# A change to a kernel

A Trainium2 kernel in raw Bass. Each change is traced through the code before it is run; then its result is given, and at the end why.

## The inputs

From the reference program:

~~~python
kernel_name = 'mk_adaln_ffn_d1_seqx_r2_4aee00'
~~~

The reference program's inputs, by name, type and shape:

~~~text
x: float32 [4, 1024, 1024]
fside_BxSxS_0: float32 [4, 1024, 1024]
cond_512: float32 [4, 256]
L0_cond_w: float32 [1024]
L0_cond_u: float32 [1024]
L0_ffn_w_r: float32 [1024]
L0_ffn_b_r: float32 []
L0_ffn_w1: float32 [1024, 4096]
L0_ffn_b1: float32 [4096]
L0_ffn_w2: float32 [4096, 1024]
L0_ffn_b2: float32 [1024]
~~~

## The kernel

This version passes the check below. Parts that the changes do not touch are left out, as marked.

~~~python
# ... lines 1 to 5 stand in the diff
FP32R = mybir.dt.float32r
FP16 = mybir.dt.float16
INT32 = mybir.dt.int32
UINT32 = mybir.dt.uint32
ALU = mybir.AluOpType
ACT = mybir.ActivationFunctionType
AXIS_X = mybir.AxisListType.X
P = 128
E30 = float(np.exp(np.float32(30.0)))
DEN_FLOOR = 1e-8
PERIOD = 6
FIRST = 1
def timetable(n_tiles, n_blocks):
# ... lines 19 to 29 stand in the diff
        slots[base + 5] += [("divide_b", i), ("keep", i)]
    end = FIRST + PERIOD * n_tiles
    slots[end] += [("score_part", n_tiles - 1), ("score", 0)]
    slots[end + 1] += [("score_rows", 0), ("rank_a", 0)]
    slots[end + 2] += [("rank_b", 0)]
    slots[end + 3] += [("one_hot", 0)]
    slots[end + 4] += [("choose", 0), ("fetch", 0)]
    for j in range(n_blocks):
# ... lines 38 to 54 stand in the diff
    return steps
def wkv_ffn(nc, x, kv, cond, w, u, w_r, b_r, w1, b1, w2, b2, y_rows, out):
    B, T, C = x.shape
    F = w1.shape[1]
    K = T // 2
    NT, NC, NB = T // P, C // P, K // P
    LOT = 1024
    LT = LOT // P
    UNITS = 2 * LT * (F // LOT)
    assert (NT, NC, NB, LT, UNITS) == (8, 8, 4, 8, 64)
    TILES = B * NC
    RING = 4
    LEAD = RING - 1
    STEPS = timetable(NC, NB)
# ... lines 69 to 71 left out
    UNIT_CREDIT, HID_CREDIT, ACC_CREDIT, OUT_CREDIT = 1, 2, 2, 1
    with ExitStack() as ctx:
        def sb(name, shape, dtype=FP32):
            return ctx.enter_context(nc.sbuf_tensor(name, shape, dtype))
        def ps(name, shape):
            return ctx.enter_context(nc.psum_tensor(name, shape, FP32))
        def sem(name):
            return ctx.enter_context(nc.semaphore(name))
        w_raw = sb("w_raw", [P, 2, LT, 2 * P])
        w_hi = [sb(f"w_hi{k}", [P, LT, P], FP32R) for k in range(RING)]
        w_lo = [sb(f"w_lo{k}", [P, LT, P], FP32R) for k in range(RING)]
        x_hi = sb("x_hi", [P, NC, K], FP32R)
        x_lo = sb("x_lo", [P, NC, K], FP32R)
        h_hi = sb("h_hi", [P, LT, K], FP32R)
        h_lo = sb("h_lo", [P, LT, K], FP32R)
# ... lines 87 to 104 stand in the diff
        tok_i = gate[:, K:K + NT].bitcast(INT32)
        slot_id = sb("slot_id", [P, K], FP16)
        tok_id = sb("tok_id", [P, NT], FP16)
# ... lines 108 to 114 stand in the diff
        dec_w = sb("dec_w", [P, NC])
        tf = sb("tf", [P, B])
        dec_f = sb("dec_f", [P, B])
        inv_c = sb("inv_c", [P, B])
        dec = sb("dec", [P, NC])
        inv_c_now = sb("inv_c_now", [P, 1])
        parts = sb("parts", [P, NT, NC])
        score = sb("score", [P, 2, NT])
        counts = sb("counts", [P, NT, 3])
        rank = sb("rank", [P, NT])
        row_base = sb("row_base", [P, 1])
        idx_y = sb("idx_y", [P, NB], UINT32)
        idx_next = sb("idx_next", [P, NB], UINT32)
        idx_now = sb("idx_now", [P, NB], UINT32)
        bank = [ps(f"bank{k}", [P, K]) for k in range(2)]
        kT = ps("kT", [P, T])
        denT = ps("denT", [P, T])
        numT = ps("numT", [P, T])
        chosen = numT[:, 0:NB]
# ... lines 134 to 137 left out
        const_dve = sem("const_dve")
        raw_loaded = [sem(f"raw_loaded{k}") for k in range(2)]
        hi_split = sem("hi_split")
        lo_split = sem("lo_split")
        unit_done = sem("unit_done")
# ... lines 143 to 149 stand in the diff
        x_copied = sem("x_copied")
        keys_done = sem("keys_done")
        exp_done = sem("exp_done")
        gate_exp = sem("gate_exp")
        ek_done = sem("ek_done")
        ekv_done = sem("ekv_done")
        gate_done = sem("gate_done")
        decay_set = sem("decay_set")
        den_step = sem("den_step")
        den_done = sem("den_done")
        num_step = sem("num_step")
        num_done = sem("num_done")
        denT_done = sem("denT_done")
        numT_done = sem("numT_done")
        rec_step = sem("rec_step")
        y_done = sem("y_done")
        y_stored = sem("y_stored")
        yw_done = sem("yw_done")
        part_done = sem("part_done")
        score_step = sem("score_step")
        score_rows_done = sem("score_rows_done")
        count_step = sem("count_step")
        hot_step = sem("hot_step")
# ... lines 173 to 175 left out
        row_fetched = [sem(f"row_fetched{j}") for j in range(NB)]
# ... lines 177 to 179 left out
        x_row_loaded = [sem(f"x_row_loaded{j}") for j in range(NB)]
        outT_done = sem("outT_done")
        out_done = sem("out_done")
        scattered = sem("scattered")
        pool_passed = sem("pool_passed")
        def wait(eng, semaphore, count):
            if not (isinstance(count, int) and count <= 0):
# ... lines 187 to 192 stand in the diff
        def _(sp):
            for k, vec in enumerate((w, u, b2)):
                sp.dma_start(vec_rows[k * NC:(k + 1) * NC, :], vec.rearrange("(t p) -> t p", p=P)).then_inc(const_loaded, 16)
            sp.dma_start(vec_rows[3 * NC:NV, :], b1.rearrange("(t p) -> t p", p=P)).then_inc(const_loaded, 16)
            sp.dma_start(cond_all, cond.partition_broadcast(P)).then_inc(const_loaded, 16)
            sp.dma_start(wr_row[:], w_r.partition_broadcast(P)).then_inc(const_loaded, 16)
            sp.dma_start(br_col[:], b_r.partition_broadcast(P)).then_inc(const_loaded, 16)
            def met():
                sp.wait_ge(const_loaded, 16 * 7)
            def load_weights(b, pair):
                lot, r = divmod(2 * pair, 2 * LT)
                if r < LT:
                    src = w1[:, lot * LOT + r * P:lot * LOT + (r + 2) * P]
                else:
                    src = w2[lot * LOT:(lot + 1) * LOT, (r - LT) * P:(r - LT + 2) * P]
                wait(sp, lo_split, UNITS * b + 2 * pair - 2)
                sp.dma_start(w_raw[:, pair % 2], src.rearrange("(k p) n -> p k n", p=P)).then_inc(raw_loaded[pair % 2], 16)
            def front_step(step, i, fb):
                n = NC * fb + i
                cs = slice(i * P, (i + 1) * P)
# ... lines 213 to 226 stand in the diff
                        for j in range(NB):
# ... lines 228 to 234 stand in the diff
            def kv_b(fb):
                return of_batch(kv.rearrange("b t c -> (b t) c"), fb)
            def x_b(fb):
# ... lines 238 to 248 stand in the diff
                        if pair < UNITS // 2:
                            load_weights(b, pair)
                        else:
                            load_weights(b + 1, pair - UNITS // 2)
                    if front:
                        for step, i in STEPS[s]:
                            front_step(step, i, b + 1)
            with sp.Fori(0, B - 1) as b:
                batch(b, True)
            batch(B - 1, False)
            sp.wait_ge(scattered, 16 * NB * B)
            sp.wait_ge(x_copied, 16 * TILES)
            sp.wait_ge(y_stored, 16 * TILES)
        @block.tensor
        def _(pe):
            pe.sem_inc(unit_done, UNIT_CREDIT)
            pe.sem_inc(outT_done, OUT_CREDIT)
            pe.wait_ge(const_loaded, 16 * 7)
            pe.wait_ge(const_pool, 2)
            nc.tensor.transpose(kT[:, 0:NV], vec_rows, ident[0:NV, 0:NV]).then_inc(const_pe, 1)
            def turn(dst, src, count, ready):
# ... lines 270 to 277 stand in the diff
                    if i == 0 and not isinstance(fb, int):
# ... lines 279 to 291 stand in the diff
                elif step == "choose":
                    pe.wait_ge(hot_step, 9 * fb + 9)
                    for j in range(NB):
                        for t in range(NT):
                            last = nc.tensor.matmul(chosen[:, j:j + 1], one_hot[:, t, j * P:(j + 1) * P],
                                                    tok_id[:, t:t + 1], start=(t == 0), stop=(t == NT - 1))
                    last.then_inc(chosen_done, 1)
                elif step == "take_rows":
                    pe.wait_ge(row_fetched[i], 16 * (fb + 1))
                    if i == 0:
                        pe.wait_ge(exp_done, 3 * NC * (fb + 1))
                    elif i == 1:
                        pe.wait_ge(idx_step, 3 * fb + 2)
                    else:
                        pe.wait_ge(x_split, NB * fb + i - 1)
                    turn(kT if i % 2 == 0 else numT, lambda k: quad[:, i, k * P:(k + 1) * P], NC, rowT_done)
            for step, i in PROLOGUE:
                front_step(step, i, 0)
            def unit(b, s):
                lot, r = divmod(s, 2 * LT)
                hidden = LT * (F // LOT) * b + LT * lot
                k_hi, k_lo = w_hi[s % RING], w_lo[s % RING]
                if r < 2:
                    pe.wait_ge(acc_done, ACC_CREDIT + hidden - 1 + r)
                elif r < LT + 2:
                    pe.wait_ge(gelu_done, hidden + r - 1)
                else:
                    pe.wait_ge(acc_done, ACC_CREDIT + hidden + r - LT - 1)
                if s == 0:
                    pe.wait_ge(x_split, NB * (b + 1))
                pe.wait_ge(lo_split, UNITS * b + s + 1)
                m_hi, m_lo = (x_hi, x_lo) if r < LT else (h_hi, h_lo)
                for k in range(LT):
# ... lines 325 to 328 left out
                    last = nc.tensor.matmul(bank[s % 2][:], k_lo[:, k, :], m_hi[:, k, :], start=False, stop=(k == LT - 1))
                last.then_inc(unit_done, 1)
            def output_back(b, front):
                pe.wait_ge(acc_done, ACC_CREDIT + LT * (F // LOT) * (b + 1))
                if front:
                    pe.wait_ge(x_split, NB * (b + 2))
                for j in range(NB):
                    if j == 3:
                        pe.wait_ge(out_done, OUT_CREDIT + NB * b + 1)
# ... lines 338 to 349 left out
        def _(act):
            act.wait_ge(const_dve, 1)
            nc.scalar.activation(dec_w[:], w_col, ACT.Exp).then_inc(const_act, 1)
            act.wait_ge(const_act, 1)
            nc.scalar.activation(dec_w[:], dec_w[:], ACT.Exp, scale=-1.0).then_inc(const_act, 1)
            act.wait_ge(const_dve, 2)
            nc.scalar.activation(tf[:], tf[:], ACT.Exp, scale=-1.0).then_inc(const_act, 1)
            def split_hi(b, s):
                pair = s // 2
                wait(act, unit_done, UNIT_CREDIT + UNITS * b + s - LEAD)
                act.wait_ge(raw_loaded[pair % 2], 16 * (UNITS // 4 * b + pair // 2 + 1))
                nc.scalar.activation(w_hi[s % RING][:], w_raw[:, pair % 2, :, (s % 2) * P:(s % 2 + 1) * P],
# ... lines 362 to 382 stand in the diff
                    src = kT if i % 2 == 0 else numT
                    nc.scalar.activation(x_hi[:, :, i * P:(i + 1) * P], src[:].rearrange("p (c r) -> p c r", r=P),
# ... lines 385 to 393 stand in the diff
                    if s + LEAD < UNITS:
                        split_hi(b, s + LEAD)
                    elif front:
                        split_hi(b + 1, s + LEAD - UNITS)
                    if r < LT:
                        m = LT * (F // LOT) * b + LT * lot + r
                        act.wait_ge(unit_done, UNIT_CREDIT + UNITS * b + s + 1)
                        act.wait_ge(hid_done, HID_CREDIT + m - 1)
                        nc.scalar.activation(h_raw[:, r % 2, :], bank[s % 2][:], ACT.Gelu_apprx_tanh,
                                             bias=b1_col[:, LT * lot + r:LT * lot + r + 1]).then_inc(gelu_done, 1)
                    if front:
                        for step, i in STEPS[s]:
                            front_step(step, i, b + 1)
# ... lines 407 to 410 left out
        def _(dve):
            dve.sem_inc(hid_done, HID_CREDIT)
            dve.sem_inc(acc_done, ACC_CREDIT)
            dve.sem_inc(out_done, OUT_CREDIT)
            dve.wait_ge(const_pe, 1)
            nc.vector.tensor_copy(cols[:], kT[:, 0:NV]).then_inc(const_dve, 1)
            nc.vector.tensor_reduce(tf[:], cond_all, AXIS_X, ALU.add).then_inc(const_dve, 1)
            dve.wait_ge(const_act, 3)
            nc.vector.tensor_scalar(tf[:], tf[:], 1.0, None, ALU.add).then_inc(const_dve, 1)
            dve.wait_ge(const_dve, 3)
            nc.vector.reciprocal(tf[:], tf[:]).then_inc(const_dve, 1)
            dve.wait_ge(const_dve, 4)
            nc.vector.tensor_scalar(dec_f[:], tf[:], 0.5, 0.5, ALU.mult, ALU.add).then_inc(const_dve, 1)
# ... lines 424 to 437 stand in the diff
                done = RANK_OPS * fb + (3 * tiles[0] - 1 if tiles[0] else 0)
                for t in tiles:
# ... lines 440 to 457 stand in the diff
                        nc.vector.tensor_scalar(inv_c_now[:], inv_c[:, bass.ds(fb, 1)], 1.0, None,
                                                ALU.mult).then_inc(decay_set, 1)
# ... lines 460 to 506 stand in the diff
                    nc.vector.tensor_reduce(score[:, 0, :], parts[:], AXIS_X, ALU.add).then_inc(score_step, 1)
                    dve.wait_ge(score_step, 3 * fb + 1)
                    nc.vector.tensor_scalar(score[:, 1, :], score[:, 0, :], br_col[:, 0:1], None,
                                            ALU.add).then_inc(score_step, 1)
                    dve.wait_ge(score_step, 3 * fb + 2)
                    dve.wait_ge(numT_done, NC * (fb + 1))
                    nc.vector.tensor_copy(nf[:].rearrange("p (t c) -> p t c", c=P),
                                          score[:, 1, :].unsqueeze(2).to_broadcast([P, NT, P])).then_inc(score_step, 1)
                elif step == "rank_a":
                    dve.wait_ge(score_rows_done, fb + 1)
                    rank_tiles(fb, range(0, NT // 2))
                elif step == "rank_b":
                    rank_tiles(fb, range(NT // 2, NT))
                elif step == "one_hot":
                    dve.wait_ge(count_step, RANK_OPS * (fb + 1))
                    nc.vector.tensor_reduce(rank[:], counts[:], AXIS_X, ALU.add).then_inc(hot_step, 1)
                    dve.wait_ge(hot_step, 9 * fb + 1)
                    dve.wait_ge(y_stored, 16 * NC * (fb + 1))
                    for t in range(NT):
                        nc.vector.tensor_scalar(one_hot[:, t, :], slot_id[:], rank[:, t:t + 1], None,
                                                ALU.is_equal).then_inc(hot_step, 1)
                elif step == "choose":
                    dve.wait_ge(chosen_done, fb + 1)
                    wait(dve, idx_copied, fb)
                    nc.vector.tensor_copy(idx_y[:], chosen).then_inc(idx_step, 1)
                    nc.vector.tensor_scalar(idx_next[:], chosen, row_base[:, 0:1], None, ALU.add).then_inc(idx_step, 1)
                    dve.wait_ge(idx_step, 3 * fb + 2)
                    nc.vector.tensor_scalar(row_base[:], row_base[:], float(T), None, ALU.add).then_inc(idx_step, 1)
                elif step == "take_rows":
                    dve.wait_ge(x_hi_done, NB * fb + i + 1)
                    src = kT if i % 2 == 0 else numT
                    rows = slice(i * P, (i + 1) * P)
                    nc.vector.tensor_tensor(x_lo[:, :, rows], src[:].rearrange("p (c r) -> p c r", r=P),
# ... lines 540 to 545 stand in the diff
                    if r < LT:
                        m = LT * (F // LOT) * b + LT * lot + r
                        dve.wait_ge(gelu_done, m + 1)
                        nc.vector.tensor_copy(h_hi[:, r, :], h_raw[:, r % 2, :]).then_inc(hid_hi_done, 1)
                        dve.wait_ge(hid_hi_done, m + 1)
                        nc.vector.tensor_tensor(h_lo[:, r, :], h_raw[:, r % 2, :], h_hi[:, r, :].bitcast(FP32),
# ... lines 552 to 561 stand in the diff
                for j in range(NB):
                    dve.wait_ge(outT_done, OUT_CREDIT + NB * b + j + 1)
                    dve.wait_ge(x_row_loaded[j], 16 * (b + 1))
                    nc.vector.tensor_tensor(x_row[:, j, :], (denT, kT, numT, denT)[j][:], x_row[:, j, :],
                                            ALU.add).then_inc(out_done, 1)
            with dve.Fori(0, B - 1) as b:
                batch(b, True)
            batch(B - 1, False)
        @block.gpsimd
        def _(pool):
            nc.gpsimd.memset(ident[:], 0.0).then_inc(const_pool, 1)
            pool.wait_ge(const_pool, 1)
            nc.gpsimd.affine_select(out=ident[:], in_=ident[:], compare_op=ALU.not_equal, fill=1.0, base=0,
                                    pattern=[[-1, P]], channel_multiplier=1).then_inc(const_pool, 1)
            nc.gpsimd.memset(before[:], 1.0).then_inc(const_pool, 1)
            nc.gpsimd.iota(iota_i, pattern=[[1, K]], base=0, channel_multiplier=0).then_inc(const_pool, 1)
            nc.gpsimd.iota(tok_i, pattern=[[P, NT]], base=0, channel_multiplier=1).then_inc(const_pool, 1)
            pool.wait_ge(const_pool, 3)
            nc.gpsimd.affine_select(out=before[:], in_=before[:], compare_op=ALU.is_gt, fill=0.0, base=0,
                                    pattern=[[-1, P]], channel_multiplier=1).then_inc(const_pool, 1)
            def passed():
                pool.sem_inc(pool_passed, 1)
            def split_lo(b, s):
                pair = s // 2
                pool.wait_ge(hi_split, UNITS * b + s + 1)
                nc.gpsimd.tensor_tensor(w_lo[s % RING][:], w_raw[:, pair % 2, :, (s % 2) * P:(s % 2 + 1) * P],
# ... lines 588 to 614 stand in the diff
                            out=quad[:, j, :], out_offset=None, in_=y_rows,
                            in_offset=bass.IndirectOffsetOnAxis(ap=idx_y[:, j:j + 1], axis=0),
                        ).then_inc(row_fetched[j], 16)
            def fetch_x_rows(fb):
                wait(pool, scattered, 16 * NB * fb)
                pool.wait_ge(idx_step, 3 * fb + 2)
                passed()
                nc.gpsimd.tensor_copy(idx_now[:], idx_next[:]).then_inc(idx_copied, 1)
                pool.wait_ge(idx_copied, fb + 1)
                passed()
                for j in range(NB):
                    nc.gpsimd.indirect_dma_start(
                        out=x_row[:, j, :], out_offset=None, in_=x_rows,
                        in_offset=bass.IndirectOffsetOnAxis(ap=idx_now[:, j:j + 1], axis=0),
                    ).then_inc(x_row_loaded[j], 16)
            def store_rows(b):
                for j in range(NB):
                    pool.wait_ge(out_done, OUT_CREDIT + NB * b + j + 1)
                    pool.wait_ge(x_copied, 16 * NC * (b + 1))
                    passed()
                    nc.gpsimd.indirect_dma_start(
                        out=out_rows, out_offset=bass.IndirectOffsetOnAxis(ap=idx_now[:, j:j + 1], axis=0),
# ... lines 637 to 665 stand in the diff
_INS = ["x", "fside_BxSxS_0", "cond_512", "L0_cond_w", "L0_cond_u", "L0_ffn_w_r", "L0_ffn_b_r",
        "L0_ffn_w1", "L0_ffn_b1", "L0_ffn_w2", "L0_ffn_b2"]
def kernel(**inputs):
    import numpy as _np
    import concourse.bacc as _bacc
    from concourse import mybir as _mybir
    from concourse.bass_utils import run_bass_kernel_spmd as _run
    nc = _bacc.Bacc("TRN2", target_bir_lowering=False, num_devices=1, dynamic_dma_scratch_size=4096)
    arrays, args = {}, []
    for name in _INS:
# ... lines 676 to 679 left out
        args.append(nc.dram_tensor(f"in_{name}", a.shape, _mybir.dt.from_np(a.dtype), kind="ExternalInput").ap())
    B, T, C = arrays["in_x"].shape
# ... lines 682 to 686 left out
~~~

## The check

Each version is built for the chip and then run in the instruction-level simulator with its race detector on. The run must end, and the outputs must be finite and agree with the reference within bounds. A version can fail by a data race, a semaphore race, a deadlock, NaN or inf, wrong values, a read of memory that it has not written, or a refusal by the build. The simulator fills memory that was never written with NaN and refuses most reads of bytes that still belong to an earlier tile. The race detector takes semaphore waits and drains, with what follows from them, as order. Queue order serves between TensorE's matmuls and transposes, except in the row-tile case below; on another engine it does not order a compute instruction's write after an earlier compute instruction's read, whatever the distance. It also counts as data races, when nothing orders them, two engines on one PSUM bank and 32-partition quadrant, reads included; two matmuls from different row tiles of one tiling mode into one bank and quadrant; and two Pool instructions in which different Q7 cores both read or both write the same 16 partitions, the cores being counted from each operand's start partition. A wait on an engine's compute instruction covers its earlier compute instructions. Most reads of SBUF or PSUM bytes last written under another tensor's name are refused, padding included.

## Change 1, to the kernel above

~~~diff
--- before.py
+++ after.py
@@ -1,5 +1,6 @@
 import numpy as np
 from contextlib import ExitStack
+from types import SimpleNamespace
 import concourse.bass as bass
 from concourse import mybir
 FP32 = mybir.dt.float32
@@ -19,11 +20,12 @@
     slots = [[] for _ in range(64)]
     for i in range(n_tiles):
         base = FIRST + PERIOD * i
-        slots[base - 3 if i else 0].append(("load", i))
+        if i:
+            slots[base - 3].append(("load", i))
         slots[base] += [("keys", i), ("weigh", i)]
         if i:
             slots[base].append(("score_part", i - 1))
-        slots[base + 1].append(("den_scans", i))
+        slots[base + 1] += [("clamp", i), ("den_scans", i)]
         slots[base + 2].append(("num_scans", i))
         slots[base + 3] += [("num_sum", i), ("den_back", i)]
         slots[base + 4] += [("num_back", i), ("divide_a", i)]
@@ -38,17 +40,19 @@
         slots[56 + j].append(("take_rows", j))
     return slots
 def prologue_steps(n_tiles, n_blocks):
-    steps = [("load", 0), ("keys", 0)]
+    steps = [("load", 0), ("load", 1), ("keys", 0), ("weigh", 0), ("clamp", 0)]
     for i in range(n_tiles):
         if i + 1 < n_tiles:
-            steps.append(("load", i + 1))
-        steps.append(("weigh", i))
+            steps += [("keys", i + 1), ("weigh", i + 1)]
+        if i + 2 < n_tiles:
+            steps.append(("load", i + 2))
+        steps += [("den_scans", i), ("den_back", i)]
         if i + 1 < n_tiles:
-            steps.append(("keys", i + 1))
-        steps.append(("den_scans", i))
+            steps.append(("clamp", i + 1))
+        steps += [(s, i) for s in ("num_scans", "num_back", "divide_a", "divide_b")]
         if i:
             steps.append(("score_part", i - 1))
-        steps += [(s, i) for s in ("den_back", "num_scans", "num_sum", "num_back", "divide_a", "divide_b", "keep")]
+        steps.append(("keep", i))
     steps.append(("score_part", n_tiles - 1))
     steps += [(s, 0) for s in ("score", "score_rows", "rank_a", "rank_b", "one_hot", "choose", "fetch")]
     steps += [("take_rows", j) for j in range(n_blocks)]
@@ -87,18 +91,25 @@
         h_raw = sb("h_raw", [P, 2, K])
         acc = sb("acc", [P, NC, K])
         x_row = sb("x_row", [P, NB, C])
-        kv_in = sb("kv_in", [P, NT, P])
-        x_in = sb("x_in", [P, NT, P])
+        def front_buffers(kv_in, x_in, gate, quad, sums, ry):
+            ek, v, euk, ekv = (quad[:, k, :] for k in range(4))
+            df, db, nf, nb = (sums[:, k, :] for k in range(4))
+            return SimpleNamespace(kv_in=kv_in, x_in=x_in, gate=gate, ek=ek, v=v, euk=euk, ekv=ekv,
+                                   df=df, db=db, nf=nf, nb=nb, rec=ry[0], y=ry[1])
+        tiles_in = sb("tiles_in", [P, 2, NT, P])
         gate = sb("gate", [P, T])
         quad = sb("quad", [P, 4, T])
-        ek, v, euk, ekv = (quad[:, k, :] for k in range(4))
-        df = sb("df", [P, T])
-        db = sb("db", [P, T])
-        nf = sb("nf", [P, T])
-        nb = sb("nb", [P, T])
+        sums = sb("sums", [P, 4, T])
         ry = sb("ry", [P, 2, T])
-        rec, y = ry[:, 0, :], ry[:, 1, :]
         one_hot = ry[:, :, :].rearrange("p a t -> p (a t)").bitcast(FP16).rearrange("p (t k) -> p t k", k=K)
+        even = front_buffers(tiles_in[:, 0], tiles_in[:, 1], gate[:, :], quad, sums, (ry[:, 0, :], ry[:, 1, :]))
+        spare = w_raw[:, :, :, :].rearrange("p a (h t) k -> p (a h) (t k)", h=2)
+        odd = front_buffers(spare[:, 0].rearrange("p (t c) -> p t c", c=P), spare[:, 1].rearrange("p (t c) -> p t c", c=P),
+                            spare[:, 2], acc[:, :, :].rearrange("p (a t) k -> p a (t k)", a=4), x_row,
+                            (spare[:, 3], h_raw[:, :, :].rearrange("p a k -> p (a k)")))
+        def buffers(fb, i):
+            return odd if isinstance(fb, int) and i % 2 else even
+        nf, db = even.nf, even.db
         ident = sb("ident", [P, P])
         before = sb("before", [P, P])
         iota_i = gate[:, 0:K].bitcast(INT32)
@@ -108,7 +119,7 @@
         wr_row = sb("wr_row", [P, C])
         br_col = sb("br_col", [P, 1])
         NV = 3 * NC + F // P
-        cond_all = nf[:, :].rearrange("p (b c) -> p b c", b=B)
+        cond_all = nf.rearrange("p (b c) -> p b c", b=B)
         vec_rows = db[0:NV, 0:P]
         cols = sb("cols", [P, NV])
         w_col, u_col, b2_col, b1_col = cols[:, 0:NC], cols[:, NC:2 * NC], cols[:, 2 * NC:3 * NC], cols[:, 3 * NC:]
@@ -143,7 +154,6 @@
         gelu_done = sem("gelu_done")
         hid_hi_done = sem("hid_hi_done")
         hid_done = sem("hid_done")
-        acc_init = sem("acc_init")
         acc_done = sem("acc_done")
         kv_loaded = sem("kv_loaded")
         x_loaded = sem("x_loaded")
@@ -187,6 +197,8 @@
                 eng.wait_ge(semaphore, count)
         def known(eng, count):
             return count if isinstance(count, int) else eng.snap(count)
+        def tiles_free(fb, n):
+            return n - 1 if isinstance(fb, int) else n
         RANK_OPS = 3 * NT - 1
         block = ctx.enter_context(nc.Block())
         @block.sync
@@ -213,14 +225,16 @@
                 if step == "load":
                     kv_src = kv_b(fb)[:, :, cs]
                     x_src = x_b(fb)[:, :, cs]
-                    n, n_copied = known(sp, n), known(sp, 16 * n)
+                    f = buffers(fb, i)
+                    free = tiles_free(fb, n)
+                    n, n_copied = known(sp, free), known(sp, 16 * free)
                     met()
                     wait(sp, keys_done, n)
-                    sp.dma_start(kv_in[:], kv_src).then_inc(kv_loaded, 16)
+                    sp.dma_start(f.kv_in, kv_src).then_inc(kv_loaded, 16)
                     met()
                     wait(sp, gate_exp, n)
                     wait(sp, x_copied, n_copied)
-                    sp.dma_start(x_in[:], x_src).then_inc(x_loaded, 16)
+                    sp.dma_start(f.x_in, x_src).then_inc(x_loaded, 16)
                 elif step == "keep":
                     y_dst = y_rows.rearrange("(t p) c -> p t c", p=P)[:, :, cs]
                     if i == 0:
@@ -228,7 +242,7 @@
                             wait(sp, row_fetched[j], 16 * fb)
                     met()
                     sp.wait_ge(y_done, n + 1)
-                    sp.dma_start(y_dst, y.rearrange("p (t c) -> p t c", c=P)).then_inc(y_stored, 16)
+                    sp.dma_start(y_dst, buffers(fb, i).y.rearrange("p (t c) -> p t c", c=P)).then_inc(y_stored, 16)
             def of_batch(rows, fb):
                 start = fb * T if isinstance(fb, int) else sp.snap(fb * T)
                 return rows[bass.ds(start, T), :].rearrange("(t p) c -> p t c", p=P)
@@ -238,11 +252,17 @@
                 return of_batch(x_rows, fb)
             for k, (step, i) in enumerate(PROLOGUE):
                 front_step(step, i, 0)
-                if (step, i) == ("load", 1):
+                if (step, i) == ("keep", NC - 1):
+                    sp.wait_ge(keys_done, NC)
+                    sp.wait_ge(gate_exp, NC)
+                    sp.wait_ge(x_copied, 16 * NC)
                     load_weights(0, 0)
+                    sp.wait_ge(part_done, NC)
                     load_weights(0, 1)
             load_weights(0, 2)
             def batch(b, front):
+                if front:
+                    front_step("load", 0, b + 1)
                 for s in range(UNITS):
                     if s % 2 == 0 and (front or s // 2 + 3 < UNITS // 2):
                         pair = s // 2 + 3
@@ -270,8 +290,15 @@
                 for k in range(count):
                     last = nc.tensor.transpose(dst[:, k * P:(k + 1) * P], src(k), ident[:])
                 last.then_inc(ready, 1)
+            def turn_sum(dst, sources, ready):
+                for k in range(NT):
+                    for a, src in enumerate(sources):
+                        last = nc.tensor.matmul(dst[:, k * P:(k + 1) * P], src[:, k * P:(k + 1) * P], ident[:],
+                                                start=(a == 0), stop=(a == len(sources) - 1))
+                last.then_inc(ready, 1)
             def front_step(step, i, fb):
                 n = NC * fb + i
+                f = buffers(fb, i)
                 if step == "keys":
                     pe.wait_ge(kv_loaded, 16 * (n + 1))
                     wait(pe, exp_done, 3 * n)
@@ -279,13 +306,19 @@
                         pe.wait_ge(out_done, OUT_CREDIT + NB * (fb - 1))
                     if isinstance(n, int) and n == 0:
                         pe.wait_ge(const_dve, 1)
-                    turn(kT, lambda k: kv_in[:, k, :], NT, keys_done)
+                    turn(kT, lambda k: f.kv_in[:, k, :], NT, keys_done)
+                elif step == "den_back" and isinstance(fb, int):
+                    pe.wait_ge(den_step, 3 * n + 3)
+                    turn_sum(denT, (f.df, f.db), denT_done)
+                elif step == "num_back" and isinstance(fb, int):
+                    pe.wait_ge(num_step, 4 * n + 4)
+                    turn_sum(numT, (f.nf, f.nb, f.euk), numT_done)
                 elif step == "den_back":
                     pe.wait_ge(den_done, n + 1)
-                    turn(denT, lambda k: df[:, k * P:(k + 1) * P], NT, denT_done)
+                    turn(denT, lambda k: f.df[:, k * P:(k + 1) * P], NT, denT_done)
                 elif step == "num_back":
                     pe.wait_ge(num_done, n + 1)
-                    turn(numT, lambda k: nf[:, k * P:(k + 1) * P], NT, numT_done)
+                    turn(numT, lambda k: f.nf[:, k * P:(k + 1) * P], NT, numT_done)
                 elif step == "score_rows":
                     pe.wait_ge(score_step, 3 * fb + 3)
                     turn(denT, lambda k: nf[:, k * P:(k + 1) * P], NT, score_rows_done)
@@ -362,21 +395,25 @@
                                      ACT.Copy).then_inc(hi_split, 1)
             def front_step(step, i, fb):
                 n = NC * fb + i
+                f = buffers(fb, i)
                 if step == "weigh":
                     act.wait_ge(keys_done, n + 1)
-                    wait(act, num_done, n)
+                    if isinstance(fb, int):
+                        wait(act, numT_done, n - 1)
+                    else:
+                        act.wait_ge(num_done, n)
                     if i == 0:
                         wait(act, rowT_done, NB * fb)
-                    nc.scalar.activation(ek, kT[:], ACT.Exp).then_inc(exp_done, 1)
-                    nc.scalar.activation(v, kT[:], ACT.Copy).then_inc(exp_done, 1)
-                    nc.scalar.activation(euk, kT[:], ACT.Exp, bias=u_col[:, i:i + 1]).then_inc(exp_done, 1)
+                    nc.scalar.activation(f.ek, kT[:], ACT.Exp).then_inc(exp_done, 1)
+                    nc.scalar.activation(f.v, kT[:], ACT.Copy).then_inc(exp_done, 1)
+                    nc.scalar.activation(f.euk, kT[:], ACT.Exp, bias=u_col[:, i:i + 1]).then_inc(exp_done, 1)
                     x_dst = out_rows[bass.ds(fb * T, T), i * P:(i + 1) * P].rearrange("(t p) c -> p t c", p=P)
                     act.wait_ge(x_loaded, 16 * (n + 1))
-                    act.dma_start(x_dst, x_in[:]).then_inc(x_copied, 16)
-                    wait(act, y_done, n)
+                    act.dma_start(x_dst, f.x_in).then_inc(x_copied, 16)
+                    wait(act, y_done, tiles_free(fb, n))
                     if isinstance(n, int) and n == 0:
-                        act.wait_ge(const_dve, 13)
-                    nc.scalar.activation(gate[:], x_in[:].rearrange("p t c -> p (t c)"), ACT.Exp,
+                        act.wait_ge(const_dve, 15)
+                    nc.scalar.activation(f.gate, f.x_in.rearrange("p t c -> p (t c)"), ACT.Exp,
                                          scale=-1.0).then_inc(gate_exp, 1)
                 elif step == "take_rows":
                     act.wait_ge(rowT_done, NB * fb + i + 1)
@@ -385,9 +422,11 @@
                                          ACT.Copy).then_inc(x_hi_done, 1)
             for step, i in PROLOGUE:
                 front_step(step, i, 0)
-                if (step, i) == ("weigh", 2):
-                    for s in range(LEAD):
-                        split_hi(0, s)
+                if step == "score":
+                    split_hi(0, 0)
+                    split_hi(0, 1)
+                elif step == "one_hot":
+                    split_hi(0, 2)
             def batch(b, front):
                 for s in range(UNITS):
                     lot, r = divmod(s, 2 * LT)
@@ -424,14 +463,15 @@
             nc.vector.tensor_scalar(inv_c[:], tf[:], 0.2, 0.8, ALU.mult, ALU.add).then_inc(const_dve, 1)
             dve.wait_ge(const_dve, 6)
             nc.vector.reciprocal(inv_c[:], inv_c[:]).then_inc(const_dve, 1)
-            nc.vector.memset(db[:, T - 1:T], 0.0).then_inc(const_dve, 1)
-            nc.vector.memset(nb[:, T - 1:T], 0.0).then_inc(const_dve, 1)
+            for f in (even, odd):
+                nc.vector.memset(f.db[:, T - 1:T], 0.0).then_inc(const_dve, 1)
+                nc.vector.memset(f.nb[:, T - 1:T], 0.0).then_inc(const_dve, 1)
             nc.vector.memset(counts[:], 0.0).then_inc(const_dve, 1)
             nc.vector.memset(row_base[:], 0.0).then_inc(const_dve, 1)
             dve.wait_ge(const_pool, 5)
             nc.vector.tensor_copy(slot_id[:], iota_i).then_inc(const_dve, 1)
             nc.vector.tensor_copy(tok_id[:], tok_i).then_inc(const_dve, 1)
-            dve.wait_ge(const_dve, 13)
+            dve.wait_ge(const_dve, 15)
             def count(out, in0, scalar, op, t):
                 nc.vector.tensor_scalar(out, in0, scalar, 0.0, op, ALU.add, accum_out=t).then_inc(count_step, 1)
             def rank_tiles(fb, tiles):
@@ -440,18 +480,23 @@
                     col = score[:, 1, t:t + 1]
                     if t:
                         wait(dve, count_step, done)
-                        count(df[:, 0:t * P], denT[:, 0:t * P], col, ALU.is_ge, counts[:, t, 0:1])
+                        count(even.df[:, 0:t * P], denT[:, 0:t * P], col, ALU.is_ge, counts[:, t, 0:1])
                         done = done + 1
                     wait(dve, count_step, done)
-                    count(df[:, t * P:T], denT[:, t * P:T], col, ALU.is_gt, counts[:, t, 1:2])
+                    count(even.df[:, t * P:T], denT[:, t * P:T], col, ALU.is_gt, counts[:, t, 1:2])
                     done = done + 1
                     dve.wait_ge(count_step, done)
-                    nc.vector.scalar_tensor_tensor(df[:, t * P:(t + 1) * P], denT[:, t * P:(t + 1) * P], col, before[:],
+                    nc.vector.scalar_tensor_tensor(even.df[:, t * P:(t + 1) * P], denT[:, t * P:(t + 1) * P], col, before[:],
                                                    ALU.is_equal, ALU.mult, accum_out=counts[:, t, 2:3]).then_inc(count_step, 1)
                     done = done + 1
             def front_step(step, i, fb):
                 n = NC * fb + i
-                if step == "den_scans":
+                f = buffers(fb, i)
+                free = tiles_free(fb, n)
+                if step == "clamp":
+                    dve.wait_ge(exp_done, 3 * n + 1)
+                    nc.vector.tensor_scalar(f.ek, f.ek, E30, None, ALU.min).then_inc(ek_done, 1)
+                elif step == "den_scans":
                     if i == 0:
                         nc.vector.tensor_scalar(dec[:], dec_w[:], dec_f[:, bass.ds(fb, 1)], None,
                                                 ALU.mult).then_inc(decay_set, 1)
@@ -460,47 +505,49 @@
                     decay = dec[:, i:i + 1].to_broadcast([P, T])
                     dve.wait_ge(decay_set, 2 * fb + 2)
                     dve.wait_ge(ek_done, n + 1)
-                    wait(dve, denT_done, n)
-                    nc.vector.tensor_tensor_scan(df[:], decay, ek, 0.0, ALU.mult, ALU.add).then_inc(den_step, 1)
-                    nc.vector.tensor_tensor_scan(db[:, T - 2::-1], ek[:, T - 1:0:-1], decay[:, 0:T - 1], 0.0,
+                    wait(dve, denT_done, free)
+                    nc.vector.tensor_tensor_scan(f.df, decay, f.ek, 0.0, ALU.mult, ALU.add).then_inc(den_step, 1)
+                    nc.vector.tensor_tensor_scan(f.db[:, T - 2::-1], f.ek[:, T - 1:0:-1], decay[:, 0:T - 1], 0.0,
                                                  ALU.add, ALU.mult).then_inc(den_step, 1)
                     dve.wait_ge(den_step, 3 * n + 1)
                     dve.wait_ge(exp_done, 3 * n + 3)
-                    nc.vector.scalar_tensor_tensor(df[:], euk, E30, df[:], ALU.min, ALU.add).then_inc(den_step, 1)
-                    dve.wait_ge(den_step, 3 * n + 3)
-                    nc.vector.tensor_tensor(df[:], df[:], db[:], ALU.add).then_inc(den_done, 1)
+                    nc.vector.scalar_tensor_tensor(f.df, f.euk, E30, f.df, ALU.min, ALU.add).then_inc(den_step, 1)
+                    if not isinstance(fb, int):
+                        dve.wait_ge(den_step, 3 * n + 3)
+                        nc.vector.tensor_tensor(f.df, f.df, f.db, ALU.add).then_inc(den_done, 1)
                 elif step == "num_scans":
                     decay = dec[:, i:i + 1].to_broadcast([P, T])
                     dve.wait_ge(ekv_done, n + 1)
-                    wait(dve, numT_done, n)
-                    nc.vector.tensor_tensor_scan(nf[:], decay, ekv, 0.0, ALU.mult, ALU.add).then_inc(num_step, 1)
-                    nc.vector.tensor_tensor_scan(nb[:, T - 2::-1], ekv[:, T - 1:0:-1], decay[:, 0:T - 1], 0.0,
+                    wait(dve, numT_done, free)
+                    nc.vector.tensor_tensor_scan(f.nf, decay, f.ekv, 0.0, ALU.mult, ALU.add).then_inc(num_step, 1)
+                    nc.vector.tensor_tensor_scan(f.nb[:, T - 2::-1], f.ekv[:, T - 1:0:-1], decay[:, 0:T - 1], 0.0,
                                                  ALU.add, ALU.mult).then_inc(num_step, 1)
-                    nc.vector.scalar_tensor_tensor(euk, euk, E30, v, ALU.min, ALU.mult).then_inc(num_step, 1)
+                    nc.vector.scalar_tensor_tensor(f.euk, f.euk, E30, f.v, ALU.min, ALU.mult).then_inc(
+                        num_step, 2 if isinstance(fb, int) else 1)
                 elif step == "num_sum":
                     dve.wait_ge(num_step, 4 * n + 2)
-                    nc.vector.tensor_tensor(nf[:], nf[:], nb[:], ALU.add).then_inc(num_step, 1)
+                    nc.vector.tensor_tensor(f.nf, f.nf, f.nb, ALU.add).then_inc(num_step, 1)
                     dve.wait_ge(num_step, 4 * n + 4)
-                    nc.vector.tensor_tensor(nf[:], nf[:], euk, ALU.add).then_inc(num_done, 1)
+                    nc.vector.tensor_tensor(f.nf, f.nf, f.euk, ALU.add).then_inc(num_done, 1)
                 elif step == "divide_a":
                     dve.wait_ge(denT_done, n + 1)
                     dve.wait_ge(gate_done, n + 1)
-                    nc.vector.scalar_tensor_tensor(rec, denT[:], DEN_FLOOR, gate[:], ALU.max,
+                    nc.vector.scalar_tensor_tensor(f.rec, denT[:], DEN_FLOOR, f.gate, ALU.max,
                                                    ALU.mult).then_inc(rec_step, 1)
                     dve.wait_ge(rec_step, 3 * n + 1)
-                    nc.vector.reciprocal(rec[:, 0:T // 2], rec[:, 0:T // 2]).then_inc(rec_step, 1)
+                    nc.vector.reciprocal(f.rec[:, 0:T // 2], f.rec[:, 0:T // 2]).then_inc(rec_step, 1)
                 elif step == "divide_b":
-                    nc.vector.reciprocal(rec[:, T // 2:], rec[:, T // 2:]).then_inc(rec_step, 1)
+                    nc.vector.reciprocal(f.rec[:, T // 2:], f.rec[:, T // 2:]).then_inc(rec_step, 1)
                     dve.wait_ge(rec_step, 3 * n + 3)
                     dve.wait_ge(numT_done, n + 1)
-                    wait(dve, y_stored, 16 * n)
-                    wait(dve, yw_done, n)
+                    wait(dve, y_stored, 16 * free)
+                    wait(dve, yw_done, free)
                     if i == 0:
                         wait(dve, chosen_done, fb)
-                    nc.vector.tensor_tensor(y, numT[:], rec, ALU.mult).then_inc(y_done, 1)
+                    nc.vector.tensor_tensor(f.y, numT[:], f.rec, ALU.mult).then_inc(y_done, 1)
                 elif step == "score_part":
                     dve.wait_ge(yw_done, n + 1)
-                    nc.vector.tensor_reduce(parts[:, :, i], rec.rearrange("p (t c) -> p t c", c=P), AXIS_X,
+                    nc.vector.tensor_reduce(parts[:, :, i], f.rec.rearrange("p (t c) -> p t c", c=P), AXIS_X,
                                             ALU.add).then_inc(part_done, 1)
                 elif step == "score":
                     dve.wait_ge(part_done, NC * (fb + 1))
@@ -540,6 +587,8 @@
                                             x_hi[:, :, rows].bitcast(FP32), ALU.subtract).then_inc(x_split, 1)
             for step, i in PROLOGUE:
                 front_step(step, i, 0)
+            dve.sem_inc(den_done, NC)
+            dve.sem_inc(num_done, NC)
             def batch(b, front):
                 for s in range(UNITS):
                     lot, r = divmod(s, 2 * LT)
@@ -552,10 +601,14 @@
                                                 ALU.subtract).then_inc(hid_done, 1)
                     else:
                         dve.wait_ge(unit_done, UNIT_CREDIT + UNITS * b + s + 1)
-                        if s == LT:
-                            dve.wait_ge(acc_init, b + 1)
-                        nc.vector.tensor_tensor(acc[:, r - LT, :], acc[:, r - LT, :], bank[s % 2][:],
-                                                ALU.add).then_inc(acc_done, 1)
+                        if lot == 0:
+                            if r == LT:
+                                dve.wait_ge(outT_done, OUT_CREDIT + NB * b)
+                            nc.vector.tensor_scalar(acc[:, r - LT, :], bank[s % 2][:], b2_col[:, r - LT:r - LT + 1], None,
+                                                    ALU.add).then_inc(acc_done, 1)
+                        else:
+                            nc.vector.tensor_tensor(acc[:, r - LT, :], acc[:, r - LT, :], bank[s % 2][:],
+                                                    ALU.add).then_inc(acc_done, 1)
                     if front:
                         for step, i in STEPS[s]:
                             front_step(step, i, b + 1)
@@ -588,27 +641,25 @@
                                         w_hi[s % RING][:].bitcast(FP32), ALU.subtract).then_inc(lo_split, 1)
             def front_step(step, i, fb):
                 n = NC * fb + i
-                if step == "weigh":
-                    pool.wait_ge(exp_done, 3 * n + 1)
-                    passed()
-                    nc.gpsimd.tensor_scalar(ek, ek, E30, 0.0, ALU.min, ALU.max).then_inc(ek_done, 1)
+                f = buffers(fb, i)
+                if step == "clamp":
                     pool.wait_ge(ek_done, n + 1)
                     pool.wait_ge(exp_done, 3 * n + 2)
-                    nc.gpsimd.tensor_tensor(ekv, ek, v, ALU.mult).then_inc(ekv_done, 1)
+                    nc.gpsimd.tensor_tensor(f.ekv, f.ek, f.v, ALU.mult).then_inc(ekv_done, 1)
                     pool.wait_ge(gate_exp, n + 1)
                     pool.wait_ge(decay_set, 2 * fb + 2)
                     passed()
-                    nc.gpsimd.tensor_scalar(gate[:], gate[:], inv_c_now[:, 0:1], inv_c_now[:, 0:1], ALU.mult,
+                    nc.gpsimd.tensor_scalar(f.gate, f.gate, inv_c_now[:, 0:1], inv_c_now[:, 0:1], ALU.mult,
                                             ALU.add).then_inc(gate_done, 1)
                 elif step == "keep":
                     pool.wait_ge(y_done, n + 1)
-                    nc.gpsimd.tensor_tensor(rec.rearrange("p (t c) -> p t c", c=P), y.rearrange("p (t c) -> p t c", c=P),
+                    nc.gpsimd.tensor_tensor(f.rec.rearrange("p (t c) -> p t c", c=P), f.y.rearrange("p (t c) -> p t c", c=P),
                                             wr_row[:, i * P:(i + 1) * P].unsqueeze(1).to_broadcast([P, NT, P]),
                                             ALU.mult).then_inc(yw_done, 1)
                 elif step == "fetch":
                     pool.wait_ge(idx_step, 3 * fb + 2)
                     pool.wait_ge(y_stored, 16 * NC * (fb + 1))
-                    pool.wait_ge(num_done, NC * (fb + 1))
+                    pool.wait_ge(numT_done, NC * (fb + 1))
                     passed()
                     for j in range(NB):
                         nc.gpsimd.indirect_dma_start(
@@ -637,29 +688,26 @@
                         in_=x_row[:, j, :], in_offset=None,
                     ).then_inc(scattered, 16)
             pool.wait_ge(const_dve, 1)
-            pool.wait_ge(const_dve, 13)
+            pool.wait_ge(const_dve, 15)
             for step, i in PROLOGUE:
                 front_step(step, i, 0)
-                if (step, i) == ("weigh", 2):
-                    for s in range(LEAD):
-                        split_lo(0, s)
-            fetch_x_rows(0)
+                if step == "score":
+                    split_lo(0, 0)
+                    split_lo(0, 1)
+                elif step == "one_hot":
+                    split_lo(0, 2)
             def batch(b, front):
                 for s in range(UNITS):
                     if s + LEAD < UNITS:
                         split_lo(b, s + LEAD)
                     elif front:
                         split_lo(b + 1, s + LEAD - UNITS)
-                    if s == 3:
-                        pool.wait_ge(outT_done, OUT_CREDIT + NB * b)
-                        passed()
-                        nc.gpsimd.tensor_copy(acc[:], b2_col.unsqueeze(2).to_broadcast([P, NC, K])).then_inc(acc_init, 1)
+                    if s == 20:
+                        fetch_x_rows(b)
                     if front:
                         for step, i in STEPS[s]:
                             front_step(step, i, b + 1)
                 store_rows(b)
-                if front:
-                    fetch_x_rows(b + 1)
             with pool.Fori(0, B - 1) as b:
                 batch(b, True)
             batch(B - 1, False)
~~~

### Trace

1. Hunks in order.
- Import of `SimpleNamespace`.
- `timetable`: `("load", 0)` leaves the slots; `clamp` is added before `den_scans`.
- `prologue_steps`: reordered; `load 0`, `load 1` come first; `num_sum` is dropped.
- Buffers: an `even` set (`tiles_in`, `gate`, `quad`, `sums`, `ry`) and an `odd` set aliasing `w_raw`, `acc`, `x_row`, `h_raw`; `odd` serves odd tiles when `fb` is an int.
- `cond_all` is re-expressed on `even.nf`.
- `acc_init` removed.
- `tiles_free` gives n−1 in the prologue.
- SP: loads use `free`; `keep` stores `f.y`; weight pairs 0, 1 move behind `keep 7`; `load 0` of the next batch moves to the top of `batch`.
- PE: `turn_sum` accumulates into `denT`, `numT`; waits on `den_step`, `num_step`.
- ACT: `weigh` waits on `numT_done`; `const_dve` 15; `split_hi` moves.
- DVE: two more memsets; `clamp`; `free` waits; credits on `den_done`, `num_done`; `acc` seeded from `bank` plus `b2_col`.
- Pool: `clamp` keeps `ekv` and gate; `fetch` waits `numT_done`; `fetch_x_rows(b)` at s = 20.

2. Aliases. `w_raw` holds 2·8·256 = 4096 floats, so `spare` is [P, 4, 1024]: kv_in, x_in, gate, rec. `acc` is 8·512 = 4096 = four rows of 1024. `x_row` is [P, 4, 1024] (NT = NC = 8 gives T = C = 1024), `h_raw` is 1024. All views keep the tensor's own name. The even set has the same bytes as before, so space is unchanged.

3. `const_dve`: five increments through `dec_f`, two for `inv_c` (7), four memsets (11), `counts`, `row_base` (13), two copies (15). This agrees with the three waits on 15. The memset of `even.db[:, T-1]` misses `vec_rows` (columns 0:128); `even.nb` is row 3, `cond_all` row 2.

4. SP prologue loads. Order on SP: load 0, load 1, load 2, keep 0, load 3, keep 1, and so on. For n = 0, `free` = −1; for n = 1, `free` = 0. `wait` is guarded by `if not (isinstance(count, int) and count <= 0)`, so `keys_done`, `gate_exp` and `x_copied` waits are all skipped for both. `met()` only waits `const_loaded` ≥ 112. Hence SP issues `dma_start(even.kv_in …).then_inc(kv_loaded, 16)`, the x load, then `dma_start(odd.kv_in …).then_inc(kv_loaded, 16)` with nothing between them that follows the completion of the first.

5. Who waits on it? PE `keys` 0: `pe.wait_ge(kv_loaded, 16 * (n + 1))`, that is ≥ 16. Does 16 mean tile 0 has landed? Before the change, load 1 waited `keys_done` ≥ 1, which follows PE's wait on 16, so one DMA was in flight at a time. Now two are. The Trainium skill, "DMA: Bandwidth & Descriptors", states that completion is not FIFO per issuing engine, and that with two DMAs in flight on one semaphore a wait can pass because the later DMA's early engine completions fill the count. There is still a single `kv_loaded = sem("kv_loaded")`. The value 16 can be met by increments of load 0, of load 1, or a mix. This is a semaphore race at the first data wait of the kernel, present on every schedule since no edge orders the second increment after the wait.

6. `x_loaded` has the same shape: x loads 0 and 1 are unordered, and ACT waits `x_loaded` ≥ 16 in `weigh` 0. Later trips keep it: load 2 waits `keys_done` ≥ 1 only, so kv loads 1 and 2 may overlap while PE waits for 32; load 7 waits `keys_done` ≥ 6 while load 6... `keys_done` ≥ 6 covers tiles 0–5, so loads 6 and 7 overlap under the wait for 112.

7. `x_copied` and `y_stored`. `weigh` 1 issues its copy without waiting for copy 0; SP's load 2 waits `x_copied` ≥ 16, which copy 1 could help fill, before overwriting `even.x_in`. `divide_b` n waits `y_stored` ≥ 16(n−1), so store n can fly beside store n−1. Both are further shared counts, met after step 5.

8. Deadlock in the prologue? DVE order: clamp 0, den_scans 0, clamp 1, num_scans 0, divide_a 0, divide_b 0, den_scans 1. Pool clamp 0 waits `ek_done` 1, `gate_exp` 1, `decay_set` 2, the last given in den_scans 0, which needs only `ek_done` 1. PE order: keys 0, keys 1, den_back 0, num_back 0, keys 2. Keys 1 waits `exp_done` 3 from weigh 0. ACT weigh 2 waits `numT_done` 1 and `y_done` 1, both from tile 0. SP load 3 follows keep 0 (`y_done` 1) and waits `keys_done` 2. Pool clamp 2 precedes keep 1 and needs gate_exp 3, which needs only `y_done` 1. No cycle turns up.

9. Counts. `den_step` gets 3 per tile, matching `3 * n + 3`. `num_step` gets 1 + 1 + 2 = 4 in the prologue, matching `4 * n + 4`; in the loop 3 plus 1 from `num_sum`. `dve.sem_inc(den_done, NC)` and `num_done` supply the 8 skipped increments, so loop waits `den_done` ≥ 9 and `num_done` ≥ 8 line up at n = 8.

10. `turn_sum`. `denT` is [128, 1024] fp32, two banks, four blocks each. Each block's group runs start to stop before the next `start=True`. The Trainium skill, "PSUM — Partial Sum Buffer", says the first matmul clears bits, not data, so finished blocks survive. `src.T @ ident` is the transpose; sums are df+db and nf+nb+euk as before. Overwrite of `denT` by den_back 1: it waits `den_step` 6, later on DVE than divide_a 0's read, and a wait covers earlier instructions.

11. Handing the aliases back. `load_weights(0, 0)` writes `w_raw[:, 0]` (kv_in, x_in) after `keys_done` 8, `gate_exp` 8, `x_copied` 128. Pair 1 (gate, rec) follows `part_done` 8. `acc` is first written at s = 8 after `unit_done`, downstream of `x_split`. `h_raw` as `odd.y` was read by the store, covered through `one_hot`'s `y_stored` 128 and the chain to `x_split`. `x_row` is refilled at s = 20 after `fetch`'s `numT_done` 8. These close.

12. `acc` seeding. At lot 0, r = 8..15 each row is written as bank plus `b2_col`, after `outT_done` ≥ 1 + 4b: the credit for b = 0, the last output transpose of b−1 otherwise. The transposes themselves are in lines left out. `fetch_x_rows(b)` at s = 20 precedes `choose` of b+1 (slot 53), which waits `idx_copied` ≥ b+1, so `idx_next` is still batch b's.

13. Weighing. No build refusal or deadlock was found, and the arithmetic is preserved. The first fault met is step 5: two kv loads in flight on `kv_loaded` with PE waiting for 16, certain on every schedule. The unordered read of `even.kv_in` by the transposes is its consequence and could be reported as a data race instead, but the wait comes first. The forecast is a semaphore race.

Verdict before the run: it fails with a semaphore race (chance of passing: 7 in 100).

### Result

The version failed with a semaphore race.

~~~text
SemaphoreRace: PE (I-503) waits for semaphore $114 kv_loaded >= 16, which can be met by SP (I-60) (incremented it to 16) and also by SP (I-64) (incremented it to 32): on hardware the wait may pass after either.
~~~

## Trying a fix

Step 5 found this fault: SP (I-60) and SP (I-64) are kv loads 0 and 1, both able to meet PE (I-503)'s `kv_loaded >= 16`. Ordering each prologue DMA after its predecessor's count also mends steps 6 and 7. Separately, `num_scans` overwrites `f.euk` without the dropped `den_step` wait.

~~~diff
--- before.py
+++ after.py
@@ -231,8 +231,10 @@
                     met()
                     wait(sp, keys_done, n)
+                    wait(sp, kv_loaded, 16 * i if isinstance(fb, int) else 0)
                     sp.dma_start(f.kv_in, kv_src).then_inc(kv_loaded, 16)
                     met()
                     wait(sp, gate_exp, n)
                     wait(sp, x_copied, n_copied)
+                    wait(sp, x_loaded, 16 * i if isinstance(fb, int) else 0)
                     sp.dma_start(f.x_in, x_src).then_inc(x_loaded, 16)
                 elif step == "keep":
@@ -243,4 +245,5 @@
                     met()
                     sp.wait_ge(y_done, n + 1)
+                    wait(sp, y_stored, 16 * i if isinstance(fb, int) else 0)
                     sp.dma_start(y_dst, buffers(fb, i).y.rearrange("p (t c) -> p t c", c=P)).then_inc(y_stored, 16)
             def of_batch(rows, fb):
@@ -410,4 +413,5 @@
                     x_dst = out_rows[bass.ds(fb * T, T), i * P:(i + 1) * P].rearrange("(t p) c -> p t c", p=P)
                     act.wait_ge(x_loaded, 16 * (n + 1))
+                    wait(act, x_copied, 16 * i if isinstance(fb, int) else 0)
                     act.dma_start(x_dst, f.x_in).then_inc(x_copied, 16)
                     wait(act, y_done, tiles_free(fb, n))
@@ -523,4 +527,5 @@
                     nc.vector.tensor_tensor_scan(f.nb[:, T - 2::-1], f.ekv[:, T - 1:0:-1], decay[:, 0:T - 1], 0.0,
                                                  ALU.add, ALU.mult).then_inc(num_step, 1)
+                    wait(dve, den_step, 3 * n + 3 if isinstance(fb, int) else 0)
                     nc.vector.scalar_tensor_tensor(f.euk, f.euk, E30, f.v, ALU.min, ALU.mult).then_inc(
                         num_step, 2 if isinstance(fb, int) else 1)
~~~

Each prologue DMA on the four shared counts now starts after the increments that earlier waits count, so none can stand in for another. The loop already has that order through `keys_done`, `gate_exp`, `x_copied` and `divide_b`. The waits look only backwards, so no cycle arises, and no count or buffer changes. The `den_step` wait orders the `euk` overwrite after its earlier read. The remaining risk is another hidden race over the aliased buffers or in left-out lines. Chance of passing: 77 in 100.

The patched version passed the check.

The pass bears out the `kv_loaded` cause; the patched version was not run on a chip. The waits cure the fault but order more than needed: consecutive kv loads, x loads, copies and stores can no longer be in flight together, though the second buffer set and early issue stay. No run tested the `x_loaded`, `x_copied`, `y_stored` or `den_step` waits alone. That last wait is not dropped in the loop, only in the prologue.

## Why change 1 failed

A wait must not be satisfiable by another DMA's increments in place of those it counts. The Trainium skill, "DMA: Bandwidth & Descriptors", gives the hardware reason: each DMA engine posts its own +1, so a later DMA's early completions can fill the count. Before the change, load 1 waited `keys_done` ≥ 1, which follows PE's wait. A chip would be harmed (not run): PE could transpose a partly landed `even.kv_in`.

The trace in hindsight. Steps 4 and 5 decided it, with the right cause: the waits that load 1 skips at `free` = 0, and PE's wait for 16.

Step 8 says "only" wrongly twice. den_scans 0 also waits `exp_done` ≥ 3, and it gives `decay_set` before its wait on `ek_done`. `gate_exp` 3 also follows ACT's waits on `keys_done` ≥ 3, `numT_done` ≥ 1 and `x_loaded` ≥ 48. Neither slip bears on the fault.

The result settles step 13's doubt: the semaphore race is reported before any data race on `even.kv_in`. The races of steps 6 and 7 were not reported, since the run stopped first; the patched version orders those DMAs too. The trace did not ask what orders the overwrite of `f.euk` after its earlier read on DVE once the prologue skips the `den_step` wait. Step 12 rested on the left-out output transposes, and step 4 on the left-out line that builds `PROLOGUE`.

To carry over. When a change lets a DMA be issued earlier, check every wait on its semaphore, not only the first. An increment that a wait does not count is safe when it is ordered after the wait, or after the increments that the wait counts. Where neither holds, give each in-flight slot its own semaphore or order the later DMA after the earlier one's full count. Several DMAs may share one semaphore where the wait counts all of them, as the waits for `16 * 7` on `const_loaded` do.
